# Node MLP stage: the first-layer product's layout over PSUM banks, the matching weight layout, and the DVE add that evicts it

A Trainium2 kernel in raw Bass, reviewed for correctness before it was run.

## The reference

~~~python
import numpy as np
import jax
import jax.numpy as jnp
def _softmax(x, axis=-1):
    return jax.nn.softmax(x, axis=axis)
def _gelu(x):
    return jax.nn.gelu(x, approximate=True)
def _silu(x):
    return jax.nn.silu(x)
def _sigmoid(x):
    return jax.nn.sigmoid(x)
def _layernorm(x, axis=-1, eps=1e-05):
    m = jnp.mean(x, axis=axis, keepdims=True)
    v = jnp.var(x, axis=axis, keepdims=True)
    return (x - m) / jnp.sqrt(v + eps)
def _scatter_add(tgt, idx, src, axis=0):
    return tgt.at[idx].add(src)
def _segment_sum(src, seg, n):
    return jax.ops.segment_sum(src, seg, n)
kernel_name = 'mk_gnn_preln_d2_gnn_r8_5284cc'
def setup_inputs(seed: int=0):
    np.random.seed(seed)
    _w = jnp.asarray
    def _rec_inputs():
        import jax
        import jax.numpy as jnp
        _gk = jax.random.key(seed)
        x = -0.0003713 + 1 * jax.random.normal(jax.random.fold_in(_gk, 1), (12500, 256), jnp.float32)
        src = jax.random.randint(jax.random.fold_in(_gk, 2), (200000,), 0, 12500, jnp.int32)
        dst = jnp.minimum((12500 * jax.random.uniform(jax.random.fold_in(_gk, 3), (200000,)) ** 2.0).astype(jnp.int32), 99999)
        _o = jnp.argsort(dst, stable=True)
        src = src[_o]
        dst = dst[_o]
        edge_attr_96 = -4.21973e-05 + 0.999841 * jax.random.normal(jax.random.fold_in(_gk, 12), (200000, 96), jnp.float32)
        return (x, src, dst, edge_attr_96)
    x, src, dst, edge_attr_96 = _rec_inputs()
    def _L0_gnn_setup():
        import jax, jax.numpy as jnp
        import numpy as np
        N_NODES = 6250
        N_EDGES = 100000
        EDGE_F = 96
        NODE_F = 256
        GLOB_F = 64
        HIDDEN = 1024
        N_GRAPHS = 8
        MLP_IN = NODE_F + 3 * EDGE_F + GLOB_F
        key = jax.random.key(seed)
        ks = jax.random.split(key, 9)
        x = jax.random.normal(ks[0], (N_NODES, NODE_F), dtype=jnp.float32)
        edge_attr = jax.random.normal(ks[1], (N_EDGES, EDGE_F), dtype=jnp.float32)
        u = jax.random.normal(ks[2], (N_GRAPHS, GLOB_F), dtype=jnp.float32)
        W1 = jax.random.normal(ks[3], (MLP_IN, HIDDEN), dtype=jnp.float32) * (1.0 / np.sqrt(MLP_IN))
        b1 = jax.random.normal(ks[4], (HIDDEN,), dtype=jnp.float32) * 0.01
        W2 = jax.random.normal(ks[5], (HIDDEN, NODE_F), dtype=jnp.float32) * (1.0 / np.sqrt(HIDDEN))
        b2 = jax.random.normal(ks[6], (NODE_F,), dtype=jnp.float32) * 0.01
        edge_index = jax.random.randint(ks[7], (2, N_EDGES), 0, N_NODES, dtype=jnp.int64 if jax.config.jax_enable_x64 else jnp.int32)
        batch = jnp.sort(jax.random.randint(ks[8], (N_NODES,), 0, N_GRAPHS, dtype=jnp.int32))
        return {'x': x, 'edge_attr': edge_attr, 'u': u, 'W1': W1, 'b1': b1, 'W2': W2, 'b2': b2, 'edge_index': edge_index, 'batch': batch}
    _L0_gnn_all = _L0_gnn_setup()
    _L0_gnn_in = {k: v for k, v in _L0_gnn_all.items() if k in ('u', 'W1', 'b1', 'W2', 'b2')}
    del _L0_gnn_all
    def _L1_gnn_setup():
        import jax, jax.numpy as jnp
        import numpy as np
        N = 6250
        E = 100000
        IN = 256
        HID = 64
        HEADS = 4
        OUT = 256
        NEG_SLOPE = 0.2
        def _gat_layer(x, src, dst, W, a_src, a_dst, b, heads, concat):
            n = x.shape[0]
            h = (x @ W).reshape(n, heads, -1)
            al_s = jnp.einsum('nhf,hf->nh', h, a_src)
            al_d = jnp.einsum('nhf,hf->nh', h, a_dst)
            e = jax.nn.leaky_relu(al_s[src] + al_d[dst], NEG_SLOPE)
            m = jax.lax.stop_gradient(jax.ops.segment_max(e, dst, num_segments=n))
            ex = jnp.exp(e - m[dst])
            denom = jax.ops.segment_sum(ex, dst, num_segments=n)
            alpha = ex / (denom[dst] + 1e-16)
            out = jax.ops.segment_sum(h[src] * alpha[:, :, None], dst, num_segments=n)
            out = out.reshape(n, -1) if concat else out.mean(axis=1)
            return out + b
        key = jax.random.key(seed)
        ks = jax.random.split(key, 12)
        s = 0.1
        return {'x': jax.random.normal(ks[0], (N, IN), jnp.float32), 'edge_index': jax.random.randint(ks[1], (2, E), 0, N, dtype=jnp.int32), 'W1': jax.random.normal(ks[2], (IN, HEADS * HID), jnp.float32) * s, 'att_src1': jax.random.normal(ks[3], (HEADS, HID), jnp.float32) * s, 'att_dst1': jax.random.normal(ks[4], (HEADS, HID), jnp.float32) * s, 'b1': jnp.zeros((HEADS * HID,), jnp.float32), 'W2': jax.random.normal(ks[5], (HEADS * HID, OUT), jnp.float32) * s, 'att_src2': jax.random.normal(ks[6], (1, OUT), jnp.float32) * s, 'att_dst2': jax.random.normal(ks[7], (1, OUT), jnp.float32) * s, 'b2': jnp.zeros((OUT,), jnp.float32)}
    _L1_gnn_all = _L1_gnn_setup()
    _L1_gnn_in = {k: v for k, v in _L1_gnn_all.items() if k in ('W1', 'att_src1', 'att_dst1', 'b1', 'W2', 'att_src2', 'att_dst2', 'b2')}
    del _L1_gnn_all
    return {'x': x, 'src': src, 'dst': dst, 'edge_attr_96': edge_attr_96, 'L0_gnn_u': _L0_gnn_in['u'], 'L0_gnn_W1': _L0_gnn_in['W1'], 'L0_gnn_b1': _L0_gnn_in['b1'], 'L0_gnn_W2': _L0_gnn_in['W2'], 'L0_gnn_b2': _L0_gnn_in['b2'], 'L1_gnn_W1': _L1_gnn_in['W1'], 'L1_gnn_att_src1': _L1_gnn_in['att_src1'], 'L1_gnn_att_dst1': _L1_gnn_in['att_dst1'], 'L1_gnn_b1': _L1_gnn_in['b1'], 'L1_gnn_W2': _L1_gnn_in['W2'], 'L1_gnn_att_src2': _L1_gnn_in['att_src2'], 'L1_gnn_att_dst2': _L1_gnn_in['att_dst2'], 'L1_gnn_b2': _L1_gnn_in['b2']}
def reference(x, src, dst, edge_attr_96, L0_gnn_u, L0_gnn_W1, L0_gnn_b1, L0_gnn_W2, L0_gnn_b2, L1_gnn_W1, L1_gnn_att_src1, L1_gnn_att_dst1, L1_gnn_b1, L1_gnn_W2, L1_gnn_att_src2, L1_gnn_att_dst2, L1_gnn_b2):
    import jax
    import jax.numpy as jnp
    def _L0_gnn_ref(x, edge_attr, u, W1, b1, W2, b2, edge_index, batch):
        import jax, jax.numpy as jnp
        import numpy as np
        N_NODES = 6250
        N_EDGES = 100000
        EDGE_F = 96
        NODE_F = 256
        GLOB_F = 64
        HIDDEN = 1024
        N_GRAPHS = 8
        MLP_IN = NODE_F + 3 * EDGE_F + GLOB_F
        col = edge_index[1]
        n = x.shape[0]
        out1 = jax.ops.segment_sum(edge_attr, col, num_segments=n)
        cnt = jax.ops.segment_sum(jnp.ones((edge_attr.shape[0], 1), edge_attr.dtype), col, num_segments=n)
        out2 = jax.ops.segment_max(edge_attr, col, num_segments=n)
        out2 = jnp.where(cnt > 0, out2, jnp.zeros_like(out2))
        out3 = out1 / jnp.maximum(cnt, 1.0)
        h = jnp.concatenate([x, out1, out2, out3, u[batch]], axis=1)
        h = jax.nn.relu(h @ W1 + b1) @ W2 + b2
        return h + x
    def _L1_gnn_ref(x, edge_index, W1, att_src1, att_dst1, b1, W2, att_src2, att_dst2, b2):
        import jax, jax.numpy as jnp
        import numpy as np
        N = 6250
        E = 100000
        IN = 256
        HID = 64
        HEADS = 4
        OUT = 256
        NEG_SLOPE = 0.2
        def _gat_layer(x, src, dst, W, a_src, a_dst, b, heads, concat):
            n = x.shape[0]
            h = (x @ W).reshape(n, heads, -1)
            al_s = jnp.einsum('nhf,hf->nh', h, a_src)
            al_d = jnp.einsum('nhf,hf->nh', h, a_dst)
            e = jax.nn.leaky_relu(al_s[src] + al_d[dst], NEG_SLOPE)
            m = jax.lax.stop_gradient(jax.ops.segment_max(e, dst, num_segments=n))
            ex = jnp.exp(e - m[dst])
            denom = jax.ops.segment_sum(ex, dst, num_segments=n)
            alpha = ex / (denom[dst] + 1e-16)
            out = jax.ops.segment_sum(h[src] * alpha[:, :, None], dst, num_segments=n)
            out = out.reshape(n, -1) if concat else out.mean(axis=1)
            return out + b
        n = x.shape[0]
        loop = jnp.arange(n, dtype=edge_index.dtype)
        ei = jnp.concatenate([edge_index, jnp.stack([loop, loop])], axis=1)
        src, dst = (ei[0], ei[1])
        h = _gat_layer(x, src, dst, W1, att_src1, att_dst1, b1, HEADS, True)
        h = jax.nn.elu(h)
        out = _gat_layer(h, src, dst, W2, att_src2, att_dst2, b2, 1, False)
        return out
    edge_index = jnp.stack([src, dst])
    batch0 = jnp.zeros((12500,), jnp.int32)
    h = jnp.maximum(_layernorm(x, axis=-1), 0.0)
    x = x + _L0_gnn_ref(h, edge_attr_96, L0_gnn_u, L0_gnn_W1, L0_gnn_b1, L0_gnn_W2, L0_gnn_b2, edge_index, batch0)
    h = jnp.maximum(_layernorm(x, axis=-1), 0.0)
    x = x + _L1_gnn_ref(h, edge_index, L1_gnn_W1, L1_gnn_att_src1, L1_gnn_att_dst1, L1_gnn_b1, L1_gnn_W2, L1_gnn_att_src2, L1_gnn_att_dst2, L1_gnn_b2)
    return x
_drawn_inputs = setup_inputs
def setup_inputs(seed=0):
    import zlib
    import numpy as np
    out = dict(_drawn_inputs(seed))
    spreads = {'L1_gnn_b1': (0.0, 0.1), 'L1_gnn_b2': (0.0, 0.1)}
    factors = {'L0_gnn_b1': 8.0, 'L0_gnn_b2': 8.0, 'L1_gnn_att_dst1': 3.874, 'L1_gnn_att_dst2': 5.247}
    for name, (base, spread) in spreads.items():
        noise = np.random.default_rng([zlib.crc32(name.encode()), seed]).standard_normal(out[name].shape)
        drawn = base * np.exp(spread * noise) if base else spread * noise
        out[name] = jnp.asarray(drawn.astype(out[name].dtype))
    for name, factor in factors.items():
        out[name] = (out[name] * factor).astype(out[name].dtype)
    return out
~~~

## The kernel before

This version failed with a data race:

~~~text
PsumBankConflict: PSUM bank conflict (core 0): DVE READ(pM1) and the earlier PE WRITE(pM1) both use PSUM bank 4, partitions 0-31, and nothing orders them: the earlier instruction is PE instruction #1072 and engine DVE is only synchronized with PE instructions through #1062. Two engines may not access one 2048-byte PSUM bank within the same 32-partition quadrant at the same time, reads included and whether or not their bytes overlap (here partitions 0-127 on PE and 0-127 on DVE): the bank is one single-ported RAM per partition and the hardware does not arbitrate. On trn2 the NEFF runs to completion and NRT reports TRAINIUM_NC_ERROR_TYPE_PSUM_COLLISION (NRT_EXEC_COMPLETED_WITH_ERR, code 1004), a colliding read can return corrupted data and a colliding Activation or DVE write is mostly dropped; measured for every pairing of a PE write, an Activation read or write and a DVE read or write in one block, clean across quadrants and across banks. Order the two with a semaphore wait, or put them on different banks. (neuron-cc's scheduler fences such pairs, in a pass concourse does not run; Tile serializes the accesses to each PSUM bank.)
Prior Instruction I-11914 :  PE Matmult out=[dt.float32@pM1_set+256:[[2048, 128], [1, 256]]] in=[dt.float32@fT_set+256:[[1536, 128], [1, 256]], dt.float32@w1e_set+1536:[[2048, 128], [1, 128]]] start_tensor_calc=False stop_tensor_calc=True tile_size=(128, 128) tile_position=(0, 0) 
[cut]
~~~

Parts that the change does not touch are left out, as marked.

~~~python
import numpy as np
from contextlib import ExitStack, contextmanager
import concourse.bass as bass
from concourse import mybir
F32 = mybir.dt.float32
BF16 = mybir.dt.bfloat16
I32 = mybir.dt.int32
ALU = mybir.AluOpType
ACT = mybir.ActivationFunctionType
AX = mybir.AxisListType
P = 128
XF = 256
EF = 96
BIG = 1e30
LN_EPS = 1e-5
PAD_NODE = 1 << 20
TB = 26
SLOTS = TB + 1
REC = 3 * SLOTS + 1
TABW = 5 * P + 3 * 4 * SLOTS + 1
class Shapes:
    def __init__(self, nodes, edges):
# ... lines 23 to 32 left out
def stage(nc, tag):
    used = []
    def sem(name):
        used.append(nc.alloc_semaphore(f"{tag}_{name}"))
# ... lines 37 to 48 left out
def structure(nc, s, io, dr, keep):
    NT, NP, NI, KT, NB, ET, EP = s.NT, s.NP, s.NI, s.KT, s.NB, s.ET, s.EP
    JB = 14
    with stage(nc, "structure") as (c, sem):
        sb = lambda n, sh, dt=F32: c.enter_context(nc.sbuf_tensor(n, sh, dt))
# ... lines 54 to 89 left out
        pp = [c.enter_context(nc.psum_tensor(f"pa{i}", [P, 512], F32)) for i in range(2)]
# ... lines 91 to 234 left out
def masks(nc, s, dr, keep):
    NI, KT, NB = s.NI, s.KT, s.NB
    with stage(nc, "masks") as (c, sem):
        sb = lambda n, sh, dt=F32: c.enter_context(nc.sbuf_tensor(n, sh, dt))
# ... lines 239 to 256 left out
        pt = [c.enter_context(nc.psum_tensor(f"pt{i}", [P, 4, P], F32)) for i in range(4)]
# ... lines 258 to 382 left out
def attention(nc, s, H, keep, dr, table, acc, adt):
    NT, NI, NB = s.NT, s.NI, s.NB
    W = XF + 2 * H
    HT = H * TB
    D = XF // H
    QT = 8
    CHUNKS = [range(q, min(q + QT, TB)) for q in range(0, TB, QT)]
    NQ = len(CHUNKS)
    DP = 2 * NQ
    EARLY = 12
    DG = EARLY // 4
    ORDER = [("T", 0), ("T", 1), ("H", 0), ("T", 2), ("T", 3), ("H", 1), ("H", 2), ("H", 3)]
    with stage(nc, f"attention{H}") as (c, sem):
        sb = lambda n, sh, dt=F32: c.enter_context(nc.sbuf_tensor(f"{n}{H}", sh, dt))
# ... lines 397 to 412 left out
        R = sb("R_", [1, H, SLOTS])
        Q = arow
# ... lines 415 to 420 left out
        pQ = c.enter_context(nc.psum_tensor(f"pQ{H}", [P, QT, P], F32))
        pA = c.enter_context(nc.psum_tensor(f"pA{H}", [P, 512], F32))
        pS = c.enter_context(nc.psum_tensor(f"pS{H}", [P, 512], F32))
        pG = [c.enter_context(nc.psum_tensor(f"pG{i}{H}", [P, 512], F32)) for i in range(4)]
# ... lines 425 to 450 left out
        PAIRS = TB // 2
        AG = (TB - EARLY) // 2
# ... lines 453 to 458 left out
        def _(sp):
# ... lines 460 to 469 left out
            def load_jv(at):
                sp.dma_start(jrow_v[:, at.par, :], dr["jrow"][:, bass.ds(at.n * TB, TB)]).then_inc(jv_in[at.par], 16)
            def step(b, first=False, chain=True, ahead=True, after=True):
                n, m, o = b.plus(1), b.plus(2), b.plus(3)
                if after:
# ... lines 475 to 500 left out
        def _(g):
            def gather(at, first=False):
                g.wait_ge(idx_in[at.par], at.fills * 16 + 16)
                if not first:
# ... lines 505 to 520 left out
        def _(pe):
            def spans(at, q, ahead):
# ... lines 523 to 526 left out
                mm.then_inc(near_ready, 1)
            def spans_T(at, q, first=False):
                if q == 0:
                    pe.wait_ge(drow_in[at.par], at.fills * 16 + 16)
# ... lines 531 to 540 left out
                mm.then_inc(near_ready, 1)
            def destinations(at, tiles, first=False):
                pe.wait_ge(near_used, NQ if first else near_at(at, "T", NQ - 1) + 1)
                for k in range(TB):
# ... lines 545 to 552 left out
            def aggregate(at, ks, ahead=True):
                for k in ks:
# ... lines 555 to 564 left out
                    if k % 2:
                        mm.then_inc(aggregated, 1)
            def step(b, first=False, chain=True, ahead=True, after=True):
                n, m = b.plus(1), b.plus(2)
                part = lambda i, j: aggregate(b, range(i, j), ahead=chain) if not first else None
# ... lines 570 to 600 left out
                pe.matmul(psF, hot[:, 1, :], keep["ones"][0:1, 0:H], start=False, stop=True,
                          skip_group_check=True).then_inc(cols_ready, 1)
                if ahead:
                    spans_T(m, 2)
# ... lines 605 to 628 left out
        def _(a):
            def hots(at, q, ahead):
                ks = CHUNKS[q]
                a.wait_ge(near_ready, near_at(at, "H", q, ahead) + 1)
                a.activation(onehot[:, ks[0]:ks[-1] + 1, :].rearrange("p k e -> p (k e)"),
                             pQ[:, 0:len(ks), :].rearrange("p k e -> p (k e)"), ACT.Relu).then_inc(near_used, 1)
            def hots_T(at, q, first=False):
                ks = CHUNKS[q]
                if first:
# ... lines 638 to 644 left out
            def weigh(at, ks):
                for k in ks:
# ... lines 647 to 649 left out
                    if k % 2:
                        ins.then_inc(weighed_act, 1)
            def step(b, first=False, chain=True, ahead=True, after=True):
                n, m = b.plus(1), b.plus(2)
                if not chain:
# ... lines 655 to 686 left out
        def _(v):
            OPS = 12
# ... lines 689 to 765 left out
            def add(at, tile, k):
# ... lines 767 to 771 left out
                v.tensor_tensor(to, to, pG[(k + 2 * at.par) % 4][:, 0:W], ALU.add).then_inc(added, 1)
            def step(b, first=False, chain=True, ahead=True, after=True):
                n = b.plus(1)
                if not first:
# ... lines 776 to 815 left out
class At:
    def __init__(self, turn, k, per=2):
# ... lines 818 to 820 left out
        self.slot = k % per
        self.half = turn + k // per
    def plus(self, d):
        return At(self.turn, self.k + d, self.per)
# ... lines 825 to 834 left out
def edge_chains(nc, s, io, dr, keep):
    EW = s.EP // P
    G = next(g for g in range(16, 0, -1) if EW % g == 0)
    NS = s.NT // 2
    HID = io["w1"].shape[1]
    HC = HID // P
    GF = io["u"].shape[1]
    N2 = 2 * P
    XB = 3
    NG = EW // G
    BUFS = 3
    with stage(nc, "edge_chains") as (c, sem):
        sb = lambda n, sh, dt=F32: c.enter_context(nc.sbuf_tensor(n, sh, dt))
        ea = sb("ea", [P, BUFS, G, EF])
        run = sb("run", [P, BUFS, G, 2, EF])
        begin = sb("begin_e", [P, 2, EF])
        nat = sb("nat", [P, EW], I32)
        nat_prev = sb("nat_prev", [P, EW], I32)
# ... lines 853 to 859 left out
        whole = sb("whole", [P, 2])
        wide = sb("wide", [P, 2, EF])
        endT = sb("end_T", [EF, 2, P])
        flagT = sb("flag_T", [EF, 2, P])
        carryT = sb("carry_T", [EF, 2, P + 1])
        carry = sb("carry_e", [P, 2, EF])
        fix = sb("fix_e", [P, 2, EF])
        pE = c.enter_context(nc.psum_tensor("pE", [EF, 4, P], F32))
        pC = c.enter_context(nc.psum_tensor("pC", [P, 2, EF], F32))
        w1h = sb("w1h", [P, 2, HID])
        w1u = sb("w1u", [GF, HID])
        b1 = sb("b1_in", [P, HC])
        u0 = sb("u0", [GF, 1])
        eps = sb("eps", [P, 1])
# ... lines 874 to 881 left out
        hrow = sb("h_pre", [P, 2, 2, XF])
        hT = sb("hT_pre", [P, 2, 2, N2])
        pre = sb("pre", [P, 2, HC, N2])
        pB = c.enter_context(nc.psum_tensor("pB", [P, HC], F32))
        pT = c.enter_context(nc.psum_tensor("pT_pre", [P, 2, N2], F32))
        pH = [c.enter_context(nc.psum_tensor(f"pH{i}", [P, 512], F32)) for i in range(4)]
# ... lines 888 to 900 left out
        LAST = (NG - 1) % BUFS
        eav = io["ea"].rearrange("(p e) f -> p e f", p=P)
        runv = dr["rows"].rearrange("(p e) f -> p e f", p=P)
        xv = io["x"].rearrange("(s t p) f -> s p t f", p=P, t=2)
        PAIR = max(1, NG // NS)
        @block.sync
        def _(sp):
# ... lines 908 to 913 left out
            for g in range(BUFS):
                load(g)
            sp.dma_start(w1h[:, :, :], io["w1"][0:XF, :].rearrange("(k p) n -> p k n", p=P)).then_inc(w_in, 16)
            sp.dma_start(w1u[:, :], io["w1"][XF + 3 * EF:XF + 3 * EF + GF, :]).then_inc(w_in, 16)
            sp.dma_start(b1[:, :], io["b1"].rearrange("(k p) -> p k", p=P), allow_slow_non_contiguous=True).then_inc(w_in, 16)
            sp.dma_start(u0[:, :], io["u"][0:1, :].rearrange("o f -> f o"), allow_slow_non_contiguous=True).then_inc(w_in, 16)
# ... lines 920 to 937 left out
        def _(a):
# ... lines 939 to 961 left out
            def turned_rows(n):
                a.wait_ge(t_ready, n + 1)
                if n >= 2:
                    a.wait_ge(product, HC * (n - 1))
                a.activation(hT[:, n % 2, :, :], pT[:, :, :], ACT.Copy).then_inc(t_copied, 1)
            def evict(n, ks):
                for k in ks:
                    a.wait_ge(product, HC * n + k + 1)
                    if k == 0 and n >= 2:
                        a.wait_ge(pre_out[n % 2], 16 * (n // 2))
                    a.activation(pre[:, n % 2, k, :], pH[k % 4][:, 0:N2], ACT.Identity, bias=b1[:, k:k + 1]).then_inc(evicted, 1)
            a.wait_ge(masked, 5)
            statistics(0)
# ... lines 975 to 979 left out
            for n in range(NS):
# ... lines 981 to 983 left out
                if n + 1 < NS:
                    normal(n + 1)
                evict(n, range(2, HC - 1))
                if n + 1 < NS:
                    turned_rows(n + 1)
                evict(n, range(HC - 1, HC))
                a.wait_ge(evicted, HC * (n + 1))
                a.dma_start(dr["pre"][n, :, :, :], pre[:, n % 2, :, :]).then_inc(pre_out[n % 2], 16)
            for i in range(2):
                a.wait_ge(pre_out[i], 16 * len(range(i, NS, 2)))
        @block.gpsimd
        def _(g):
# ... lines 996 to 998 left out
            for i in range(BUFS):
                g.wait_ge(stored[i], 16 * len(range(i, NG, BUFS)))
            g.indirect_dma_start(out=fix[:, :, :].rearrange("p m f -> p (m f)"), out_offset=None, in_=dr["rows"],
                                 in_offset=bass.IndirectOffsetOnAxis(ap=head_i[:, 0:1], axis=0)).then_inc(fix_in, 16)
            g.wait_ge(fixed, 2)
            g.indirect_dma_start(out=dr["rows"], out_offset=bass.IndirectOffsetOnAxis(ap=head_i[:, 0:1], axis=0),
                                 in_=fix[:, :, :].rearrange("p m f -> p (m f)"), in_offset=None).then_inc(fix_out, 16)
            g.wait_ge(fix_out, 16)
        @block.tensor
        def _(pe):
            pe.wait_ge(w_in, 16 * 4)
            for k in range(HC):
                mm = pe.matmul(pB[:, k:k + 1], w1u[:, k * P:(k + 1) * P], u0[:, :], start=True, stop=True,
                               skip_group_check=True)
            mm.then_inc(bias_ready, 1)
            def turn(n):
# ... lines 1015 to 1021 left out
            def multiply(n, ks):
                if ks[0] == 0:
                    pe.wait_ge(t_copied, n + 1)
                for k in ks:
                    if HC * n + k >= 4:
                        pe.wait_ge(evicted, HC * n + k - 3)
                    for i in range(2):
                        mm = pe.matmul(pH[k % 4][:, 0:N2], w1h[:, i, k * P:(k + 1) * P], hT[:, n % 2, i, :],
                                       start=(i == 0), stop=(i == 1))
                    mm.then_inc(product, 1)
            turn(0)
            for n in range(NS):
                multiply(n, range(0, HC - 2))
                if n + 1 < NS:
                    turn(n + 1)
                multiply(n, range(HC - 2, HC))
            pe.wait_ge(heads, 2)
            for m in range(2):
                pe.matmul(pE[:, m, :], wide[:, m, :], keep["ident"][:, :], start=True, stop=True, skip_group_check=True)
            pe.wait_ge(chained, 2 * EW)
            for m in range(2):
# ... lines 1043 to 1045 left out
            for m in range(2):
                mm = pe.transpose(pC[:, m, :], carryT[:, m, 0:P], keep["ident"][0:EF, 0:EF])
            mm.then_inc(back, 1)
        @block.vector
        def _(v):
# ... lines 1051 to 1102 left out
            for m in range(2):
                v.tensor_copy(wide[:, m, :], whole[:, m:m + 1].to_broadcast([P, EF])).then_inc(masked, 1)
            v.wait_ge(masked, 14)
            v.sem_inc(heads, 1)
# ... lines 1107 to 1132 left out
def node_mlp(nc, s, io, dr, keep):
    NT, NS = s.NT, s.NT // 2
    HID = io["w1"].shape[1]
    HC = HID // P
    H = 4
    WG = XF + 2 * H
    N2 = 2 * P
    KK = HC // 2
    R = 3 * EF - 2 * P
    with stage(nc, "node_mlp") as (c, sem):
        sb = lambda n, sh, dt=F32: c.enter_context(nc.sbuf_tensor(n, sh, dt))
        pb = lambda n: c.enter_context(nc.psum_tensor(n, [P, 512], F32))
        w1e = sb("w1e", [P, 2, HID])
        w1r = sb("w1r", [P, HC // 4, P])
        w2 = sb("w2", [P, HC, XF])
        b2 = sb("b2", [P, XF])
        wg = sb("wg", [P, 2, WG])
        att = sb("att", [P, 2, XF])
        tmp = sb("tmp_att", [P, XF])
        has = sb("has", [P, NT])
        inv = sb("inv", [P, NT])
        x = sb("x_rows", [P, 2, 2, XF])
        agg = sb("agg_rows", [P, 2, 2, 2 * EF])
        idx = sb("idx_agg", [P, 2, 2], I32)
        hrow = sb("h_rows", [P, 2, 2, XF])
        feat = sb("feat", [P, 2, 2, 3 * P])
        res = sb("res", [P, 2, 2, XF])
        pre = sb("pre_in", [P, 2, HC, N2])
        fT = sb("fT", [P, 2, 3, N2])
        hid = sb("hid", [P, 2, HC, N2])
        x1 = sb("x1_rows", [P, 2, 2, XF])
        h1 = sb("h1_rows", [P, 2, XF])
        h1T = sb("h1T", [P, 2, N2])
        grow = sb("g_rows", [P, 2, 2, XF + H])
        st = sb("bn_st", [P, 2, 2, 6])
        mv = sb("bn_mv", [P, 2, 2, 2])
        var = sb("var", [P, 2, 2])
        root = sb("root", [P, 2, 2])
        rstd = sb("rstd", [P, 2, 2])
        nb = sb("nb", [P, 2, 2])
        pF0, pM2, pG, pGo = pb("pF0"), pb("pM2"), pb("pG_"), pb("pGo")
        pF1 = pG
        pM1 = c.enter_context(nc.psum_tensor("pM1", [P, 4, 512], F32))
        x_in = [sem("x_in0"), sem("x_in1")]
        agg_in = [sem("agg_in0"), sem("agg_in1")]
        x1_out = [sem("x1_out0"), sem("x1_out1")]
        g_out = [sem("g_out0"), sem("g_out1")]
        w_in, vec, idx_ready = sem("w_in"), sem("vec_c"), sem("idx_ready")
        pre_in = [sem("pre_in0"), sem("pre_in1")]
        hid_ready = sem("hid_ready")
        var_ready = [sem("var_ready0"), sem("var_ready1")]
        root_ready = [sem("root_ready0"), sem("root_ready1")]
        nb_ready = [sem("nb_ready0"), sem("nb_ready1")]
        stats = [sem("stats0"), sem("stats1")]
        summed = sem("summed_c")
        h_ready, h1_ready, feat_ready, res_ready = sem("h_ready"), sem("h1_ready"), sem("feat_ready"), sem("res_ready")
        t_ready, t_copied, m1_ready, m1_added = sem("t_ready"), sem("t_copied"), sem("m1_ready"), sem("m1_added")
        rest_ready = sem("rest_ready")
        projected = sem("projected")
        m2_ready, x1_ready, gt_ready, gt_copied = sem("m2_ready"), sem("x1_ready"), sem("gt_ready"), sem("gt_copied")
        go_ready, go_copied = sem("go_ready"), sem("go_copied")
        passed, passed_pe, passed_v = sem("passed_pool"), sem("passed_pe"), sem("passed_vector")
        block = c.enter_context(nc.Block())
        LOOP = 3
        LOOP_END = LOOP + max(0, (NS - 2 - LOOP) // 2) * 2
        xv = io["x"].rearrange("(s t p) f -> s p t f", p=P, t=2)
        x1v = dr["x1"].rearrange("(s t p) f -> s p t f", p=P, t=2)
        gv = dr["table1"].rearrange("(s t p) f -> s p t f", p=P, t=2)
        tile2 = lambda view, n: view[bass.ds(n, 1), :, :, :].rearrange("o p t f -> (o p) t f")
        def all_steps(eng, step, first=-1):
            steps(eng, first, LOOP, LOOP_END, NS + 1, step)
        @block.sync
        def _(sp):
            sp.dma_start(w1e[:, :, :], io["w1"][XF:XF + 2 * P, :].rearrange("(k p) n -> p k n", p=P)).then_inc(w_in, 16)
            rest = io["w1"][XF + 2 * P:XF + 3 * EF, :].rearrange("r (q g n) -> g r q n", g=4, n=P)
            for g in range(4):
                sp.dma_start(w1r[g * R:(g + 1) * R, :, :], rest[g]).then_inc(w_in, 16)
            sp.dma_start(w2[:, :, :], io["w2"].rearrange("(k p) n -> p k n", p=P)).then_inc(w_in, 16)
            sp.dma_start(b2[:, :], io["b2"].unsqueeze(0).to_broadcast([P, XF])).then_inc(w_in, 16)
            sp.dma_start(wg[:, :, 0:XF], io["g1_w"].rearrange("(k p) n -> p k n", p=P)).then_inc(w_in, 16)
            for m, name in enumerate(("g1_src", "g1_dst")):
                sp.dma_start(att[:, m, :], io[name].rearrange("h d -> (h d)").unsqueeze(0)
                             .to_broadcast([P, XF])).then_inc(w_in, 16)
            def step(at, n):
                if n is None or n + 2 < NS:
                    if n is None or n >= 0:
                        sp.wait_ge(res_ready, at.n + 1)
                    nxt = at.plus(2)
                    if n is None or n + 2 >= 1:
                        sp.dma_start(x[:, nxt.par, :, :], tile2(xv, nxt.n)).then_inc(x_in[nxt.par], 16)
                        if n is None or n + 2 >= 2:
                            sp.wait_ge(m1_added, at.n * KK + (KK + 2))
                        sp.dma_start(pre[:, nxt.par, :, :], tile2(dr["pre"], nxt.n)).then_inc(pre_in[nxt.par], 16)
                prev = at.plus(-1)
                if n is None or n >= 1:
                    sp.wait_ge(x1_ready, prev.n + 2)
                    sp.dma_start(tile2(x1v, prev.n), x1[:, prev.par, :, :]).then_inc(x1_out[prev.par], 16)
                    sp.wait_ge(go_copied, prev.n * 2 + 3)
                    sp.dma_start(tile2(gv, prev.n), grow[:, prev.par, :, :]).then_inc(g_out[prev.par], 16)
            sp.dma_start(x[:, 0, :, :], tile2(xv, 0)).then_inc(x_in[0], 16)
            sp.dma_start(pre[:, 0, :, :], tile2(dr["pre"], 0)).then_inc(pre_in[0], 16)
            all_steps(sp, step)
            for q in (x1_out, g_out):
# ... lines 1236 to 1238 left out
        def _(g):
            def step(at, n):
                if n is not None and n >= NS:
                    return
                if n is None or n >= 2:
                    g.wait_ge(feat_ready, at.n - 1)
                g.tensor_copy(idx[:, at.par, :], keep["end_i"][:, bass.ds(at.n * 2, 2)]).then_inc(idx_ready, 1)
                g.wait_ge(idx_ready, at.n + 1)
                g.sem_inc(passed, 1)
                for t in range(2):
                    g.indirect_dma_start(
                        out=agg[:, at.par, t, :], out_offset=None, in_=dr["rows"],
                        in_offset=bass.IndirectOffsetOnAxis(ap=idx[:, at.par, t:t + 1], axis=0),
                    ).then_inc(agg_in[at.par], 16)
            all_steps(g, step, first=0)
        @block.tensor
        def _(pe):
            pe.wait_ge(w_in, 16 * 10)
            pe.wait_ge(projected, 1)
            def step(at, n):
                nxt, prev = at.plus(1), at.plus(-1)
                mlp = n is None or 0 <= n < NS
                if mlp:
                    pe.wait_ge(t_copied, at.n + 2)
                    for q in range(HC // 4):
                        if n != 0 or q:
                            pe.wait_ge(m1_added, at.n * KK + 2 * q)
                        half = slice(q * N2, (q + 1) * N2)
                        for g in range(4):
                            rows = slice(g * R, (g + 1) * R)
                            pe.matmul(pM1[:, g, half], w1r[rows, q, :], fT[rows, at.par, 2, :],
                                      start=True, stop=False, skip_group_check=True)
                        for g in range(4):
                            k = 4 * q + g
                            for i in range(2):
                                mm = pe.matmul(pM1[:, g, half], w1e[:, i, k * P:(k + 1) * P], fT[:, at.par, i, :],
                                               start=False, stop=(i == 1), skip_group_check=True)
                            if g % 2:
                                mm.then_inc(m1_ready, 1)
                if n is None or n >= 1:
                    pe.wait_ge(h1_ready, prev.n * 2 + 2)
                    pe.wait_ge(t_copied, at.n + 2)
                    pe.sem_inc(passed_pe, 1)
                    for t in range(2):
                        for i in range(2):
                            mm = pe.transpose(pG[:, i * N2 + t * P:i * N2 + (t + 1) * P], h1[:, t, i * P:(i + 1) * P],
                                              keep["ident"][:, :])
                    mm.then_inc(gt_ready, 1)
                if n is None or n + 1 < NS:
                    pe.wait_ge(feat_ready, nxt.n + 1)
                    pe.sem_inc(passed_pe, 1)
                    for t in range(2):
                        for i in range(2):
                            mm = pe.transpose(pF0[:, i * N2 + t * P:i * N2 + (t + 1) * P],
                                              feat[:, nxt.par, t, i * P:(i + 1) * P], keep["ident"][:, :])
                    mm.then_inc(t_ready, 1)
                if n is None or n >= 1:
                    pe.wait_ge(gt_copied, prev.n + 2)
                if n is None or n + 1 < NS:
                    for t in range(2):
                        mm = pe.transpose(pF1[:, t * P:(t + 1) * P], feat[:, nxt.par, t, 2 * P:3 * P], keep["ident"][:, :])
                    mm.then_inc(rest_ready, 1)
                if mlp:
                    pe.wait_ge(hid_ready, at.n * KK + KK)
                    pe.wait_ge(x1_ready, at.n + 1)
                for t in range(2):
# ... lines 1305 to 1309 left out
                    if mlp:
                        for k in range(HC):
                            mm = pe.matmul(pM2[:, t * XF:(t + 1) * XF], hid[:, at.par, k, t * P:(t + 1) * P], w2[:, k, :],
                                           start=(k == 0), stop=(k == HC - 1), skip_group_check=True)
                        if t:
                            mm.then_inc(m2_ready, 1)
            all_steps(pe, step)
        @block.scalar
        def _(a):
            def hidden(at, kk):
                a.wait_ge(m1_added, at.n * KK + (kk + 3))
                pair = hid[:, at.par, 2 * kk:2 * kk + 2, :]
                a.activation(pair, pair, ACT.Relu).then_inc(hid_ready, 1)
            def roots(at, w):
# ... lines 1324 to 1351 left out
        def _(v):
# ... lines 1353 to 1376 left out
            def result(at, n):
                if n is None or n >= 2:
                    v.wait_ge(x1_out[at.par], at.half * 16)
                v.wait_ge(m2_ready, at.n + 1)
                v.tensor_tensor(x1[:, at.par, :, :], res[:, at.par, :, :],
                                pM2[:, :].rearrange("p (t f) -> p t f", t=2), ALU.add).then_inc(x1_ready, 1)
                v.wait_ge(x1_ready, at.n + 2)
                statistics(at, 1, x1[:, at.par, :, :])
            def features(at):
                v.wait_ge(agg_in[at.par], at.half * 32 + 32)
                for t in range(2):
                    j = at.n * 2 + t
                    v.tensor_scalar(feat[:, at.par, t, 0:2 * EF], agg[:, at.par, t, :],
                                    has[:, bass.ds(j, 1)], None, ALU.mult)
                    v.tensor_scalar(feat[:, at.par, t, 2 * EF:2 * P], agg[:, at.par, t, 0:EF - R],
                                    inv[:, bass.ds(j, 1)], None, ALU.mult)
                    ins = v.tensor_scalar(feat[:, at.par, t, 2 * P:3 * P].rearrange("p (g r) -> p g r", g=4),
                                          agg[:, at.par, t, EF - R:EF].unsqueeze(1).to_broadcast([P, 4, R]),
                                          inv[:, bass.ds(j, 1)], None, ALU.mult)
                ins.then_inc(feat_ready, 1)
            def add_first(at, kk):
                if kk == 0:
                    v.wait_ge(pre_in[at.par], at.half * 16 + 16)
                v.wait_ge(m1_ready, at.n * KK + (kk + 1))
                b0, half = 2 * (kk % 2), kk // 2 * N2
                v.tensor_tensor(hid[:, at.par, 2 * kk:2 * kk + 2, :], pM1[:, b0:b0 + 2, half:half + N2],
                                pre[:, at.par, 2 * kk:2 * kk + 2, :], ALU.add).then_inc(m1_added, 1)
            def residual(at):
                v.wait_ge(h_ready, at.n * 2 + 2)
                v.tensor_tensor(res[:, at.par, :, :], x[:, at.par, :, :], hrow[:, at.par, :, :], ALU.add).then_inc(summed, 1)
                v.wait_ge(summed, at.n + 1)
                v.tensor_tensor(res[:, at.par, :, :], res[:, at.par, :, :],
                                b2[:, :].unsqueeze(1).to_broadcast([P, 2, XF]), ALU.add).then_inc(res_ready, 1)
            def step(at, n):
                nxt, prev = at.plus(1), at.plus(-1)
                back = n is None or n >= 1
                front = n is None or n + 1 < NS
                mlp = n is None or 0 <= n < NS
                if back:
                    result(prev, None if n is None else n - 1)
                if mlp:
                    add_first(at, 0)
                if front:
                    v.wait_ge(x_in[nxt.par], nxt.half * 16 + 16)
                    statistics(nxt, 0, x[:, nxt.par, :, :])
                if back:
                    inverse(prev, 1)
                if mlp:
                    add_first(at, 1)
                if front:
                    inverse(nxt, 0)
# ... lines 1428 to 1434 left out
                if front:
                    v.wait_ge(t_ready, nxt.n + 1)
                    v.tensor_copy(fT[:, nxt.par, 0:2, :].rearrange("p i n -> p (i n)"), pF0[:, :])
                    v.wait_ge(rest_ready, nxt.n + 1)
                    v.tensor_copy(fT[:, nxt.par, 2, :], pF1[:, 0:N2]).then_inc(t_copied, 1)
                if back:
                    for t in range(2):
                        v.wait_ge(go_ready, prev.n * 2 + (t + 1))
                        if t == 0 and (n is None or n >= 3):
                            v.wait_ge(g_out[prev.par], prev.half * 16)
                        v.tensor_copy(keep["ald"][:, bass.ds(prev.n * 2 + t, 1), :].rearrange("p o h -> p (o h)"),
                                      pGo[:, XF + H:WG])
# ... lines 1447 to 1454 left out
            v.sem_inc(go_copied, 1)
            v.sem_inc(m1_added, 2)
            all_steps(v, step)
def open_layer(nc, s, H, keep, adt):
    NT = s.NT
    with stage(nc, f"open_layer{H}") as (c, sem):
        rest = c.enter_context(nc.sbuf_tensor(f"rest{H}", [P, NT, H], F32))
# ... lines 1462 to 1464 left out
        def _(v):
            chain = Chain(v, vec)
            ald = keep["ald"][:, :, 0:H]
            chain(v.tensor_copy(adt[:, :, 0, :], ald))
            chain(v.tensor_tensor(rest[:, :, :], ald, adt[:, :, 0, :], ALU.subtract))
            chain(v.tensor_copy(adt[:, :, 1, :], rest[:, :, :]))
            chain(v.tensor_tensor(rest[:, :, :], rest[:, :, :], adt[:, :, 1, :], ALU.subtract))
            chain(v.tensor_copy(adt[:, :, 2, :], rest[:, :, :]))
def close_layer(nc, s, H, io, dr, keep, acc, last):
    NT = s.NT
    D = XF // H
    WG = XF + 2
    BUFS = 4
    table = dr["table2"] if last else dr["table1"]
    bias_in = io["g2_b"] if last else io["g1_b"]
    with stage(nc, f"close_layer{H}") as (c, sem):
        sb = lambda n, sh, dt=F32: c.enter_context(nc.sbuf_tensor(f"{n}_cl{H}", sh, dt))
        pb = lambda n: c.enter_context(nc.psum_tensor(f"{n}_cl{H}", [P, 512], F32))
# ... lines 1483 to 1503 left out
        att = sb("att", [P, 2, XF])
        pT = [pb("pT0"), pb("pT1")]
        pO = [pb("pO0"), pb("pO1")]
        own_in = [sem(f"own_in{i}") for i in range(BUFS)]
        out_done = [sem(f"out_done{i}") for i in range(BUFS)]
# ... lines 1509 to 1513 left out
        LOOP = 2 * BUFS
        LOOP_END = LOOP + max(0, (NT - BUFS - LOOP) // BUFS) * BUFS
# ... lines 1516 to 1518 left out
        END = NT if last else NT + 2
# ... lines 1520 to 1549 left out
        def _(g):
            def step(at, n):
                if n is not None and n >= NT:
                    return
                loads = 32 if last else 16
                g.wait_ge(own_in[at.slot], at.half * loads + loads)
                if n is None or n >= 2:
                    g.wait_ge(y_ready, at.n - 1)
# ... lines 1558 to 1588 left out
        def _(a):
# ... lines 1590 to 1592 left out
            def step(at, n):
# ... lines 1594 to 1599 left out
                if n is None or n >= 2:
                    prev = at.plus(-2)
                    a.wait_ge(o_ready, prev.n + 1)
                    if n is None or n - 2 >= BUFS:
                        a.wait_ge(out_done[prev.slot], prev.half * 16)
                    for name, col in (("als", XF), ("ald", XF + 1)):
                        a.activation(keep[name][:, bass.ds(prev.n, 1), 0:1].rearrange("p o h -> p (o h)"),
# ... lines 1607 to 1618 left out
        def _(v):
# ... lines 1620 to 1643 left out
            def output(at, n):
# ... lines 1645 to 1648 left out
                if last and (n is None or n >= BUFS):
                    v.wait_ge(out_done[at.slot], at.half * 16)
                sums = acc[:, bass.ds(at.n, 1), 0:XF].rearrange("p o f -> p (o f)")
                part = ga[:, bass.ds(at.n, 1), :].rearrange("p o h -> p (o h)")
                if last:
                    v.wait_ge(own_in[at.slot], at.half * 32 + 32)
                    done(v.scalar_tensor_tensor(out=t1[:, at.par, :], in0=sums, scalar=part, in1=xrow[:, at.slot, :],
                                                op0=ALU.mult, op1=ALU.add))
# ... lines 1657 to 1675 left out
def setup(nc, s, keep):
    with stage(nc, "setup") as (c, sem):
        diag = c.enter_context(nc.sbuf_tensor("diag", [P, P], I32))
        cols = c.enter_context(nc.sbuf_tensor("cols", [P, P], I32))
# ... lines 1680 to 1682 left out
        def _(g):
            g.iota(diag[:, :], pattern=[[1, P]], base=0, channel_multiplier=-1).then_inc(filled, 1)
            g.iota(cols[:, :], pattern=[[1, P]], base=0, channel_multiplier=0).then_inc(filled, 1)
            g.memset(keep["ones"][:, :], 1.0).then_inc(filled, 1)
            g.wait_ge(filled, 3)
        @block.vector
        def _(v):
            v.wait_ge(filled, 3)
            v.tensor_scalar(keep["ident"][:, :], diag[:, :], 0.0, None, ALU.is_equal).then_inc(filled, 1)
            v.tensor_copy(keep["iota"][:, :], cols[:, :]).then_inc(filled, 1)
            v.wait_ge(filled, 5)
def clear(nc, acc, NT):
# ... lines 1695 to 1705 left out
def gnn_layer_then_gat(nc, s, io):
    H1, H2 = io["g1_src"].shape[0], io["g2_src"].shape[0]
    dram = lambda n, sh, dt=F32: nc.dram_tensor(n, sh, dt).ap()
    dr = dict(tab=dram("tab_d", [s.NI, TABW]), drow=dram("drow_d", [5, s.NI, P], BF16), src=dram("src_d", [P, s.NL], I32), jrow=dram("jrow_d", [1, s.NL], I32), ends=dram("ends_d", [3, s.NI]),
              rows=dram("rows_d", [s.EP, 2 * EF]), pre=dram("pre_d", [s.NT // 2, P, io["w1"].shape[1] // P, 2 * P]), x1=dram("x1_d", [s.NP, XF]),
              table1=dram("table1_d", [s.NP, XF + H1]), table2=dram("table2_d", [s.NP, XF + H2]))
    with ExitStack() as c:
        sb = lambda n, sh, dt=F32: c.enter_context(nc.sbuf_tensor(n, sh, dt))
        keep = dict(ident=sb("k_ident", [P, P]), iota=sb("k_iota", [P, P], BF16), ones=sb("k_ones", [P, 16]),
# ... lines 1715 to 1718 left out
                    items_in=c.enter_context(nc.semaphore("items_in")))
        setup(nc, s, keep)
        with ExitStack() as c2:
            for name in ("D", "Nx", "S"):
                keep[name] = c2.enter_context(nc.sbuf_tensor(f"k_{name}", [P, s.KT, P], I32))
            keep["jrow"] = c2.enter_context(nc.sbuf_tensor("k_jrow", [1, s.NL], I32))
            keep["src"] = c2.enter_context(nc.sbuf_tensor("k_src", [P, s.NL], I32))
# ... lines 1726 to 1731 left out
        for layer, H in ((1, H1), (2, H2)):
            with ExitStack() as c3:
                adt = c3.enter_context(nc.sbuf_tensor(f"adt{layer}", [P, s.NT, 3, H], BF16))
# ... lines 1735 to 1737 left out
_NAMES = dict(L0_gnn_u="u", L0_gnn_W1="w1", L0_gnn_b1="b1", L0_gnn_W2="w2", L0_gnn_b2="b2",
              L1_gnn_W1="g1_w", L1_gnn_att_src1="g1_src", L1_gnn_att_dst1="g1_dst", L1_gnn_b1="g1_b",
              L1_gnn_W2="g2_w", L1_gnn_att_src2="g2_src", L1_gnn_att_dst2="g2_dst", L1_gnn_b2="g2_b")
def kernel(**inputs):
# ... lines 1742 to 1748 left out
    arrays = dict(x=np.zeros((s.NP, XF), x.dtype), src=np.zeros(s.EP, src.dtype),
                  dst=around[1:-1].copy(), dst_prev=around[:-2].copy(), dst_next=around[2:].copy(),
                  ea=np.zeros((s.EP, EF), ea.dtype))
    arrays["x"][:s.N] = x
    arrays["src"][:s.E] = src
    arrays["ea"][:s.E] = ea
    for name, short in _NAMES.items():
        arrays[short] = np.ascontiguousarray(inputs[name])
    nc = bacc.Bacc("TRN2", target_bir_lowering=False, num_devices=1)
    io = {n: nc.dram_tensor(f"in_{n}", a.shape, mybir.dt.from_np(a.dtype), kind="ExternalInput").ap()
          for n, a in arrays.items()}
    io["out"] = nc.dram_tensor("out_x", (s.NP, XF), F32, kind="ExternalOutput").ap()
# ... lines 1761 to 1764 left out
~~~

## The change

The first MLP layer of `node_mlp` now gives each pair of hidden chunks its own PSUM bank: bank `kk` holds chunks `2*kk` and `2*kk+1` in its two halves. The 32-row remainder of the contraction still runs as row-tiled matmuls, four per half, one per row group. The remainder weights `w1r` are re-laid so that row group `kk` carries the two chunks of bank `kk`. PE signals `m1_ready` once per finished bank, and DVE adds `pre` to the whole bank in one contiguous instruction while PE fills the next bank. PE starts a new step only after every add of the step before.

~~~diff
--- before.py
+++ after.py
@@ -1171,9 +1171,9 @@
         rstd = sb("rstd", [P, 2, 2])
         nb = sb("nb", [P, 2, 2])
         pF0, pM2, pG, pGo = pb("pF0"), pb("pM2"), pb("pG_"), pb("pGo")
         pF1 = pG
-        pM1 = c.enter_context(nc.psum_tensor("pM1", [P, 4, 512], F32))
+        pM1 = [pb(f"pM1{i}") for i in range(4)]
         x_in = [sem("x_in0"), sem("x_in1")]
         agg_in = [sem("agg_in0"), sem("agg_in1")]
         x1_out = [sem("x1_out0"), sem("x1_out1")]
         g_out = [sem("g_out0"), sem("g_out1")]
@@ -1203,9 +1203,9 @@
             steps(eng, first, LOOP, LOOP_END, NS + 1, step)
         @block.sync
         def _(sp):
             sp.dma_start(w1e[:, :, :], io["w1"][XF:XF + 2 * P, :].rearrange("(k p) n -> p k n", p=P)).then_inc(w_in, 16)
-            rest = io["w1"][XF + 2 * P:XF + 3 * EF, :].rearrange("r (q g n) -> g r q n", g=4, n=P)
+            rest = io["w1"][XF + 2 * P:XF + 3 * EF, :].rearrange("r (g q n) -> g r q n", g=4, n=P)
             for g in range(4):
                 sp.dma_start(w1r[g * R:(g + 1) * R, :, :], rest[g]).then_inc(w_in, 16)
             sp.dma_start(w2[:, :, :], io["w2"].rearrange("(k p) n -> p k n", p=P)).then_inc(w_in, 16)
             sp.dma_start(b2[:, :], io["b2"].unsqueeze(0).to_broadcast([P, XF])).then_inc(w_in, 16)
@@ -1259,23 +1259,21 @@
                 nxt, prev = at.plus(1), at.plus(-1)
                 mlp = n is None or 0 <= n < NS
                 if mlp:
                     pe.wait_ge(t_copied, at.n + 2)
-                    for q in range(HC // 4):
-                        if n != 0 or q:
-                            pe.wait_ge(m1_added, at.n * KK + 2 * q)
-                        half = slice(q * N2, (q + 1) * N2)
-                        for g in range(4):
-                            rows = slice(g * R, (g + 1) * R)
-                            pe.matmul(pM1[:, g, half], w1r[rows, q, :], fT[rows, at.par, 2, :],
-                                      start=True, stop=False, skip_group_check=True)
-                        for g in range(4):
-                            k = 4 * q + g
+                    pe.wait_ge(m1_added, at.n * KK + 2)
+                    for h in range(2):
+                        for kk in range(KK):
+                            rows = slice(kk * R, (kk + 1) * R)
+                            pe.matmul(pM1[kk][:, h * N2:(h + 1) * N2], w1r[rows, h, :], fT[rows, at.par, 2, :],
+                                      start=(h == 0), stop=False, skip_group_check=True)
+                    for kk in range(KK):
+                        for h in range(2):
+                            cols = slice((2 * kk + h) * P, (2 * kk + h + 1) * P)
                             for i in range(2):
-                                mm = pe.matmul(pM1[:, g, half], w1e[:, i, k * P:(k + 1) * P], fT[:, at.par, i, :],
+                                mm = pe.matmul(pM1[kk][:, h * N2:(h + 1) * N2], w1e[:, i, cols], fT[:, at.par, i, :],
                                                start=False, stop=(i == 1), skip_group_check=True)
-                            if g % 2:
-                                mm.then_inc(m1_ready, 1)
+                        mm.then_inc(m1_ready, 1)
                 if n is None or n >= 1:
                     pe.wait_ge(h1_ready, prev.n * 2 + 2)
                     pe.wait_ge(t_copied, at.n + 2)
                     pe.sem_inc(passed_pe, 1)
@@ -1397,11 +1395,10 @@
             def add_first(at, kk):
                 if kk == 0:
                     v.wait_ge(pre_in[at.par], at.half * 16 + 16)
                 v.wait_ge(m1_ready, at.n * KK + (kk + 1))
-                b0, half = 2 * (kk % 2), kk // 2 * N2
-                v.tensor_tensor(hid[:, at.par, 2 * kk:2 * kk + 2, :], pM1[:, b0:b0 + 2, half:half + N2],
-                                pre[:, at.par, 2 * kk:2 * kk + 2, :], ALU.add).then_inc(m1_added, 1)
+                v.tensor_tensor(hid[:, at.par, 2 * kk:2 * kk + 2, :].rearrange("p k n -> p (k n)"), pM1[kk][:, :],
+                                pre[:, at.par, 2 * kk:2 * kk + 2, :].rearrange("p k n -> p (k n)"), ALU.add).then_inc(m1_added, 1)
             def residual(at):
                 v.wait_ge(h_ready, at.n * 2 + 2)
                 v.tensor_tensor(res[:, at.par, :, :], x[:, at.par, :, :], hrow[:, at.par, :, :], ALU.add).then_inc(summed, 1)
                 v.wait_ge(summed, at.n + 1)
~~~

## The check

The check is the build for the chip, then a run in the instruction-level simulator with its race detector on. The run must end, and the outputs must be finite and agree with the reference within bounds. The ways it can end:

A. it passes
B. a data race: two accesses to the same memory (SBUF, PSUM or DRAM) that nothing orders, a PSUM bank conflict among them
C. a semaphore race: a wait that different increments can meet, or an increment or clear that is not ordered with a wait and can change what the wait sees
D. deadlock or hang: instructions wait on each other for ever, whether the build finds the cycle, the simulator stops, or the run times out
E. NaN or inf turns up in an output or on the way
F. wrong values: finite, but they differ from the reference by more than the check allows
G. a read of memory that was never written or still holds another tile's data, or an access out of bounds
H. the build refuses the kernel: no space, an operand or instruction that the hardware rules do not allow, or a check of the builder such as low-precision accumulation
I. the chip stops the program with an error

## The review, before the run

Sizes: HID = 1024, HC = 8, KK = 4, N2 = 256, R = 32, NS = 49.

**PSUM bank order inside a step.** The old layout put the two halves of one bank in different adds, so DVE read a bank that PE was still filling. Now every write to bank `kk` precedes its increment. The remainder matmuls for all banks come first. Then the `w1e` matmuls run bank by bank, and `mm.then_inc(m1_ready, 1)` sits on the bank's last matmul. DVE waits `m1_ready >= at.n * KK + (kk + 1)`, with four increments and four adds per step. While DVE reads bank kk, PE writes only later banks. Safe.

**Order across steps.** `pe.wait_ge(m1_added, at.n * KK + 2)`: the initial `v.sem_inc(m1_added, 2)` plus 4 per step gives 4n+2 exactly when all adds of steps 0..n-1 are done. For n = 0 the initial increment meets it.

PE also waits `hid_ready >= at.n * KK + KK` before the second product of each step, and Relu waits for each add. The new wait is therefore already met when reached and cannot add a cycle. The other waits on `m1_added` (`kk + 3`, `KK + 2`) keep their meaning.

**Written bits.** Per bank the first write is `h == 0` with `start=True`, which clears the bits of the whole bank in all four quadrants (the Trainium skill's PSUM page). The `h == 1` remainder matmul has `start=False`; it meets clear bits in columns 256–511 and overwrites. The `w1e` matmuls then add. No later `start` touches the bank in that step. Safe.

**Row tiles.** Row group kk writes only bank kk, so no two row tiles meet in one bank. The previous run already executed row-tiled matmuls at all four positions.

**Weight layout.** `"r (g q n) -> g r q n"` gives column g·256 + q·128 + n, so `w1r[rows, h, :]` is chunk 2·kk + h. `cols` in `w1e` selects the same chunk, and `hid`, `pre` and `w2` are indexed by it too. The loads into `w1r` keep shape [32, 2, 128]. `w_in` still totals ten DMAs.

**Shapes and space.** `pM1[kk][:, :]` is [128, 512]; the two rearranged pairs are contiguous 2×256. Four `pb` tensors plus `pF0`, `pM2`, `pG`, `pGo` fill the eight banks. The DVE instruction has one PSUM input.

**Other buffers.** `hid[par]` is rewritten after `result(prev)` waits on `m2_ready`. `pre[par]` is reloaded after `m1_added` covers the step. `fT[par]` is rewritten after `m1_ready` of the following step. `pF1 = pG` is fenced by `gt_copied` one way and `t_copied` the other.

**Least trusted place.** It lies outside the change, in PE's back half: `pe.wait_ge(t_copied, at.n + 2)` under `n >= 1`. The visible increments are one per `front` step, 49 in all. The wait of 2 at n = 0 implies one initial increment, giving 50. At n = NS = 49 the wait asks for 51. One more increment must stand in the omitted DVE lines, or the stage hangs on its last step.

The failed run stopped in the first MLP product, in step 0 by its operands, so it proves nothing here. Every other seeded count checked (`gt_copied`, `go_copied`, `x1_ready`) comes out right at n = NS, which suggests that the hidden lines supply the extra one.

**Numerics.** The same fp32 products are summed in nearly the same order. No risk seen.

The changed code closes the reported conflict and no new one was found; what remains is mostly the unseen lines.

A 70%, B 8%, C 4%, D 11%, E 1%, F 3%, G 1%, H 1%, I 1%

Forecast: A.

## The result

The version deadlocked.

~~~text
DeadlockException: Deadlock detected!
simulate(): machine quiescent with 6 timeline(s) still parked — deadlock:
  core 0 I-11779: parked on SemWait { wait: SyncWait { sync_type: semaphore, id: 139, ant_name: Some("node_mlp_go_copied"), wait_mode: sem_ge_imm, wait_value: Some(99), wait_reg: None }, receive_overhead_ns: 0 }
  core 0 I-12380: parked on SemWait { wait: SyncWait { sync_type: semaphore, id: 129, ant_name: Some("node_mlp_t_copied"), wait_mode: sem_ge_imm, wait_value: Some(51), wait_reg: None }, receive_overhead_ns: 12 }
  core 0 I-13191: parked on SemWait { wait: SyncWait { sync_type: semaphore, id: 136, ant_name: Some("node_mlp_gt_ready"), wait_mode: sem_ge_imm, wait_value: Some(49), wait_reg: None }, receive_overhead_ns: 7 }
  core 0 I-13193: parked on DeviceAcquire { device: Engine { engine: DVE, component: WAIT_STAGE }, role: OTHER, parts: DeviceParts { mask: 65535, mode: 0 } }
  core 0 I-13207: parked on SemWait { wait: SyncWait { sync_type: semaphore, id: 97, ant_name: Some("barrier_Pool_Activation_PE_DVE_SP_release"), wait_mode: sem_ge_imm, wait_value: Some(1), wait_reg: None }, receive_overhead_ns: 4 }
  core 0 I-13215: parked on SemWait { wait: SyncWait { sync_type: semaphore, id: 96, ant_name: Some("barrier_Pool_Activation_PE_DVE_SP_gather"), wait_mode: sem_ge_imm, wait_value: Some(4), wait_reg: None }, receive_overhead_ns: 8 }
  The program has branches, so an instruction said to be still to come may never run.
  Core 0: PE is stuck at I-12380 (EventSemaphore, just before kernel.py:1282): node_mlp_t_copied (Sem129) is 50 and must be >= 51. Everything found on this core that adds to it has run; DVE I-13124 (TensorCopy, kernel.py:1436) is the last in program order.
  Core 0: ACT is stuck at I-13207 (EventSemaphore, just after kernel.py:1327): barrier_Pool_Activation_PE_DVE_SP_release (Sem97) is 0 and must be >= 1. PL I-13216 (EventSemaphore, just before kernel.py:40) would add 4, but comes 1 instruction after I-13215, where PL is stuck; 15 more instructions would add to it.
  Core 0: PL is stuck at I-13215 (EventSemaphore, just before kernel.py:40): barrier_Pool_Activation_PE_DVE_SP_gather (Sem96) is 1 and must be >= 4. SP I-13212 (Drain) would add 1, but comes 4 instructions after I-11779, where SP is stuck; 62 more instructions would add to it.
  Core 0: DVE is stuck at I-13191 (TensorCopy, kernel.py:1431): node_mlp_gt_ready (Sem136) is 48 and must be >= 49. PE I-12384 (Matmult, kernel.py:1282) would add 1, but comes 4 instructions after I-12380, where PE is stuck.
[cut]
~~~

## The repair

A later version passed the same check. Against the failing version:

~~~diff
--- before.py
+++ after.py
@@ -1269,19 +1269,18 @@
                     for kk in range(KK):
                         for h in range(2):
                             cols = slice((2 * kk + h) * P, (2 * kk + h + 1) * P)
                             for i in range(2):
                                 mm = pe.matmul(pM1[kk][:, h * N2:(h + 1) * N2], w1e[:, i, cols], fT[:, at.par, i, :],
                                                start=False, stop=(i == 1), skip_group_check=True)
                         mm.then_inc(m1_ready, 1)
                 if n is None or n >= 1:
                     pe.wait_ge(h1_ready, prev.n * 2 + 2)
-                    pe.wait_ge(t_copied, at.n + 2)
                     pe.sem_inc(passed_pe, 1)
                     for t in range(2):
                         for i in range(2):
                             mm = pe.transpose(pG[:, i * N2 + t * P:i * N2 + (t + 1) * P], h1[:, t, i * P:(i + 1) * P],
                                               keep["ident"][:, :])
                     mm.then_inc(gt_ready, 1)
                 if n is None or n + 1 < NS:
                     pe.wait_ge(feat_ready, nxt.n + 1)
                     pe.sem_inc(passed_pe, 1)
~~~

## Why

The fault is one line in PE's step of `node_mlp`, under `if n is None or n >= 1:`.

`pe.wait_ge(t_copied, at.n + 2)`

The block feeds the back half of the step, so it runs for n = 1 to NS. The tool's numbers fix the step. PE needs `node_mlp_t_copied` at 51 = n + 2, so it stands at n = 49. SP needs `node_mlp_go_copied` at 99 = `prev.n * 2 + 3`, so `prev.n` is 48. 12,500 nodes fill 49 pairs of 128-row tiles, so NS = 49 and this is the last step.

The visible producer of the count is DVE's `v.tensor_copy(fT[:, nxt.par, 2, :], pF1[:, 0:N2]).then_inc(t_copied, 1)`. It stands under `if front`, which means n + 1 < NS, so it runs for n = -1 to 47, which is 49 times. The tool shows a final count of 50, so one further increment exists. It must come before step 0's product, because `pe.wait_ge(t_copied, at.n + 2)` at the top of the `mlp` branch needs 2 at n = 0. The line that gives it is not printed.

In DVE's program order the last increment is I-13124, before I-13191, where DVE now stands. The tool says that everything that adds to this semaphore has run. No engine holds back the 51st increment: it does not exist.

The rest follows in order. PE stops at I-12380, ahead of the `pG` transposes. The last of those, I-12384, would raise `gt_ready` from 48 to 49, and DVE's I-13191 waits for that. DVE therefore never finishes step 49, so SP's wait for `go_copied` at 99 stays unmet. ACT and Pool are already at the closing barrier.

For n = 1 to 48 the faulty wait does no harm and adds nothing. `mlp` is true there, and the same wait with the same value stands at the top of the step. Only at n = 49, where `mlp` is false, is it the first wait for its value, and that value is out of reach.

The repair deletes exactly this line and touches nothing else. This is a cure. The order the wait could supply to these transposes is that DVE has finished copying `pF1` out before PE writes `pG`, which is the same bank. The `mlp` wait gives that order for n up to 48. Before step 49, the last copy out of `pF1` is the one in DVE's step 47, which brings the count to 50. PE already waited for 50 at the top of step 48. DVE's earlier reads of `pG` as h1 data are covered by `pe.wait_ge(gt_copied, prev.n + 2)`, which in step 48 asks for 49.

The line stood in the version before as well. That version stopped on a PSUM conflict in the first-layer product, which runs only for n < 49, so it never reached this wait at n = 49. The new bank layout, weight layout and DVE add have nothing to do with the deadlock, and the passing version keeps them.

## On a chip

The chip would hang as well: PE would wait on a count that no instruction ever reaches, and DVE and SP would wait behind it. This rests on the code's counts and on the Trainium skill's "Debugging Trainium Hangs", which names unsatisfiable semaphore waits as a kernel-level cause; no chip run is shown.

## The review in hindsight

The review found the exact line and its numbers: 49 increments plus an initial one make 50, and "At n = NS = 49 the wait asks for 51." It then forecast A and gave D 11%.

The step that went wrong is "Every other seeded count checked (`gt_copied`, `go_copied`, `x1_ready`) comes out right at n = NS, which suggests that the hidden lines supply the extra one." Those counters belong to the back half, which runs to n = NS. `t_copied` is raised under `if front`, which ends at n = NS - 2, so their agreement says nothing about it.

The printed code argued against an extra increment. A second initial one would let `pe.wait_ge(t_copied, at.n + 2)` pass at n = 0 before `fT` had been copied. A later one would have to come after the last copy to `fT`, which is at n = 47, or it would let the product of a later step start before its copy. Only an increment without a copy could meet the wait.

The review also placed the earlier failure "in step 0 by its operands". The `fT_set+256` operand shows only parity 0, an even step. The conclusion that the earlier run proved nothing about the last step was right.

Its account of banks, written bits and weight layout agrees with the runs: this run reached step 49 with no conflict reported, and the later version passed.

## What to carry to other kernels

For each semaphore wait in a software pipeline, compare the range of steps in which the wait runs with the range in which its producer increments, and work out the last step with numbers. A wait keyed to the step number, placed in a back-half branch that outlives a front-half producer, can be redundant in every step but the last and unmeetable there. When a failing version stopped early, the waits after that point have not been tested, so a repair of the early fault calls for a fresh count of the tail. A shortfall found in the count should not be closed with an increment that no line shows.
